# Causal masking of the diagonal score blocks in attention: mask matmuls replaced by spare contraction rows plus a GpSimd select after the exponential

A Trainium2 kernel in raw Bass, reviewed for correctness before it was run.

## The reference

~~~python
import numpy as np
import jax
import jax.numpy as jnp
def _softmax(x, axis=-1):
    return jax.nn.softmax(x, axis=axis)
def _gelu(x):
    return jax.nn.gelu(x, approximate=True)
def _silu(x):
    return jax.nn.silu(x)
def _sigmoid(x):
    return jax.nn.sigmoid(x)
def _layernorm(x, axis=-1, eps=1e-05):
    m = jnp.mean(x, axis=axis, keepdims=True)
    v = jnp.var(x, axis=axis, keepdims=True)
    return (x - m) / jnp.sqrt(v + eps)
def _scatter_add(tgt, idx, src, axis=0):
    return tgt.at[idx].add(src)
def _segment_sum(src, seg, n):
    return jax.ops.segment_sum(src, seg, n)
kernel_name = 'mk_macaron_d1_jaxref_r8_ac6f80'
def setup_inputs(seed: int=0):
    np.random.seed(seed)
    _w = jnp.asarray
    def _L0_attn_setup():
        import math
        import jax, jax.numpy as jnp
        import numpy as np
        D_MODEL = 128
        NUM_HEADS = 16
        NUM_KV_HEADS = 4
        D_HEAD = D_MODEL // NUM_HEADS
        SEQ = 512
        BATCH = 1
        key = jax.random.key(seed)
        ks = jax.random.split(key, 9)
        s = 0.02
        dkv = NUM_KV_HEADS * D_HEAD
        inp = {'qkv': jax.random.normal(ks[0], (BATCH, SEQ, D_MODEL), jnp.float32), 'Wq': jax.random.normal(ks[1], (D_MODEL, D_MODEL), jnp.float32) * s, 'bq': jnp.zeros((D_MODEL,), jnp.float32), 'Wk': jax.random.normal(ks[2], (D_MODEL, dkv), jnp.float32) * s, 'bk': jnp.zeros((dkv,), jnp.float32), 'Wv': jax.random.normal(ks[3], (D_MODEL, dkv), jnp.float32) * s, 'bv': jnp.zeros((dkv,), jnp.float32), 'Wo': jax.random.normal(ks[4], (D_MODEL, D_MODEL), jnp.float32) * s, 'bo': jnp.zeros((D_MODEL,), jnp.float32), 'slopes': jnp.exp2(-jnp.linspace(0.0, 7.0, NUM_HEADS)).astype(jnp.float32)}
        return inp
    _L0_attn_in = _L0_attn_setup()
    def _L0_ffn_setup():
        import jax, jax.numpy as jnp
        import numpy as np
        H = 128
        I = 64
        E = 8
        K = 2
        SI = I * 2
        B, S = (2, 128)
        def _mlp(x, gw, uw, dw):
            return jax.nn.silu(x @ gw.T) * (x @ uw.T) @ dw.T
        key = jax.random.key(seed)
        ks = jax.random.split(key, 9)
        s = 0.02
        return {'x': jax.random.normal(ks[0], (B, S, H), jnp.float32), 'gate_w': jax.random.normal(ks[1], (E, H), jnp.float32) * s, 'lb_bias': jnp.zeros((E,), jnp.float32), 'expert_gate_w': jax.random.normal(ks[2], (E, I, H), jnp.float32) * s, 'expert_up_w': jax.random.normal(ks[3], (E, I, H), jnp.float32) * s, 'expert_down_w': jax.random.normal(ks[4], (E, H, I), jnp.float32) * s, 'shared_gate_w': jax.random.normal(ks[5], (SI, H), jnp.float32) * s, 'shared_up_w': jax.random.normal(ks[6], (SI, H), jnp.float32) * s, 'shared_down_w': jax.random.normal(ks[7], (H, SI), jnp.float32) * s}
    _L0_ffn_in = _L0_ffn_setup()
    _d = {'L0_attn_qkv': _L0_attn_in['qkv'], 'L0_attn_Wq': _L0_attn_in['Wq'], 'L0_attn_bq': _L0_attn_in['bq'], 'L0_attn_Wk': _L0_attn_in['Wk'], 'L0_attn_bk': _L0_attn_in['bk'], 'L0_attn_Wv': _L0_attn_in['Wv'], 'L0_attn_bv': _L0_attn_in['bv'], 'L0_attn_Wo': _L0_attn_in['Wo'], 'L0_attn_bo': _L0_attn_in['bo'], 'L0_attn_slopes': _L0_attn_in['slopes'], 'L0_ffn_gate_w': _L0_ffn_in['gate_w'], 'L0_ffn_lb_bias': _L0_ffn_in['lb_bias'], 'L0_ffn_expert_gate_w': _L0_ffn_in['expert_gate_w'], 'L0_ffn_expert_up_w': _L0_ffn_in['expert_up_w'], 'L0_ffn_expert_down_w': _L0_ffn_in['expert_down_w'], 'L0_ffn_shared_gate_w': _L0_ffn_in['shared_gate_w'], 'L0_ffn_shared_up_w': _L0_ffn_in['shared_up_w'], 'L0_ffn_shared_down_w': _L0_ffn_in['shared_down_w']}
    _x0 = _d['L0_attn_qkv']
    _d['L0_attn_qkv'] = jax.random.normal(jax.random.fold_in(jax.random.key(seed), 1), (4, 1024, 128), dtype=_x0.dtype)
    del _x0
    return _d
def reference(L0_attn_qkv, L0_attn_Wq, L0_attn_bq, L0_attn_Wk, L0_attn_bk, L0_attn_Wv, L0_attn_bv, L0_attn_Wo, L0_attn_bo, L0_attn_slopes, L0_ffn_gate_w, L0_ffn_lb_bias, L0_ffn_expert_gate_w, L0_ffn_expert_up_w, L0_ffn_expert_down_w, L0_ffn_shared_gate_w, L0_ffn_shared_up_w, L0_ffn_shared_down_w):
    def _L0_attn_ref(qkv, Wq, bq, Wk, bk, Wv, bv, Wo, bo, slopes):
        import math
        import jax, jax.numpy as jnp
        import numpy as np
        D_MODEL = 128
        NUM_HEADS = 16
        NUM_KV_HEADS = 4
        D_HEAD = D_MODEL // NUM_HEADS
        SEQ = 512
        BATCH = 1
        B, S, D = qkv.shape
        H, KVH, dh = (NUM_HEADS, NUM_KV_HEADS, D_HEAD)
        G = H // KVH
        scale = 1.0 / math.sqrt(dh)
        q = (qkv @ Wq + bq).reshape(B, S, H, dh).transpose(0, 2, 1, 3)
        k = (qkv @ Wk + bk).reshape(B, S, KVH, dh).transpose(0, 2, 1, 3)
        v = (qkv @ Wv + bv).reshape(B, S, KVH, dh).transpose(0, 2, 1, 3)
        qg = q.reshape(B, KVH, G, S, dh)
        scores = jnp.einsum('bhgqd,bhkd->bhgqk', qg, k) * scale
        rel = jnp.arange(S, dtype=jnp.float32)[None, :] - jnp.arange(S, dtype=jnp.float32)[:, None]
        bias = slopes.reshape(KVH, G, 1, 1) * rel
        causal = jnp.tril(jnp.ones((S, S), dtype=bool))
        bias = jnp.where(causal, bias, -jnp.inf)
        attn = jax.nn.softmax(scores + bias[None], axis=-1)
        out = jnp.einsum('bhgqk,bhkd->bhgqd', attn, v)
        out = out.reshape(B, H, S, dh).transpose(0, 2, 1, 3).reshape(B, S, D)
        return out @ Wo + bo
    def _L0_ffn_ref(x, gate_w, lb_bias, expert_gate_w, expert_up_w, expert_down_w, shared_gate_w, shared_up_w, shared_down_w):
        import jax, jax.numpy as jnp
        import numpy as np
        H = 128
        I = 64
        E = 8
        K = 2
        SI = I * 2
        B, S = (2, 128)
        def _mlp(x, gw, uw, dw):
            return jax.nn.silu(x @ gw.T) * (x @ uw.T) @ dw.T
        b, s, h = x.shape
        xf = x.reshape(-1, h)
        logits = xf @ gate_w.T + lb_bias
        scores = jax.nn.sigmoid(logits.astype(jnp.float32))
        topw, topi = jax.lax.top_k(scores, K)
        topw = (topw / (topw.sum(-1, keepdims=True) + 1e-08)).astype(x.dtype)
        out = jnp.zeros_like(xf)
        for e in range(E):
            m = topi == e
            sel = m.any(axis=-1)
            cnt = m.sum()
            wmean = (topw * m).sum() / jnp.maximum(cnt, 1).astype(topw.dtype)
            y = _mlp(xf, expert_gate_w[e], expert_up_w[e], expert_down_w[e])
            out = out + jnp.where(sel[:, None], y * wmean, jnp.zeros((), x.dtype))
        out = out.reshape(b, s, h)
        out = out + _mlp(x, shared_gate_w, shared_up_w, shared_down_w)
        return out
    x = L0_attn_qkv
    x = x + 0.5 * _L0_ffn_ref(_layernorm(x, axis=-1), L0_ffn_gate_w, L0_ffn_lb_bias, L0_ffn_expert_gate_w, L0_ffn_expert_up_w, L0_ffn_expert_down_w, L0_ffn_shared_gate_w, L0_ffn_shared_up_w, L0_ffn_shared_down_w)
    x = x + _L0_attn_ref(_layernorm(x, axis=-1), L0_attn_Wq, L0_attn_bq, L0_attn_Wk, L0_attn_bk, L0_attn_Wv, L0_attn_bv, L0_attn_Wo, L0_attn_bo, L0_attn_slopes)
    x = x + 0.5 * _L0_ffn_ref(_layernorm(x, axis=-1), L0_ffn_gate_w, L0_ffn_lb_bias, L0_ffn_expert_gate_w, L0_ffn_expert_up_w, L0_ffn_expert_down_w, L0_ffn_shared_gate_w, L0_ffn_shared_up_w, L0_ffn_shared_down_w)
    return x
_drawn_inputs = setup_inputs
def setup_inputs(seed=0):
    import zlib
    import numpy as np
    out = dict(_drawn_inputs(seed))
    spreads = {'L0_attn_bq': (0.0, 0.8),
     'L0_attn_bk': (0.0, 0.8),
     'L0_attn_bv': (0.0, 0.268),
     'L0_attn_bo': (0.0, 0.1),
     'L0_ffn_lb_bias': (0.0, 0.8)}
    factors = {'L0_attn_Wq': 8.0,
     'L0_attn_Wk': 8.0,
     'L0_attn_Wv': 3.293,
     'L0_attn_slopes': 4.059,
     'L0_ffn_gate_w': 8.0,
     'L0_ffn_expert_gate_w': 8.0,
     'L0_ffn_expert_up_w': 8.0,
     'L0_ffn_expert_down_w': 8.0,
     'L0_ffn_shared_gate_w': 8.0,
     'L0_ffn_shared_up_w': 8.0,
     'L0_ffn_shared_down_w': 8.0}
    for name, (base, spread) in spreads.items():
        noise = np.random.default_rng([zlib.crc32(name.encode()), seed]).standard_normal(out[name].shape)
        drawn = base * np.exp(spread * noise) if base else spread * noise
        out[name] = jnp.asarray(drawn.astype(out[name].dtype))
    for name, factor in factors.items():
        out[name] = (out[name] * factor).astype(out[name].dtype)
    return out
~~~

## The kernel before

This version passed the check below.

Parts that the change does not touch are left out, as marked.

~~~python
from collections import namedtuple
from contextlib import ExitStack
import concourse.bass as bass
from concourse import mybir
F32 = mybir.dt.float32
BF16 = mybir.dt.bfloat16
ALU = mybir.AluOpType
ACT = mybir.ActivationFunctionType
AX = mybir.AxisListType
P = 128
BATCH, SEQ, DM = 4, 1024, 128
TILES = BATCH * SEQ // P
GT = 4
GN = GT * P
GROUPS = TILES // GT
HEADS, KVH, DH = 16, 4, 8
HPG = HEADS // KVH
UNITS = BATCH * KVH
EXPERTS, INTER = 8, 64
HT = (EXPERTS * INTER + 2 * INTER) // P
MT = EXPERTS * INTER // P
EPS = 1e-5
LOWEST = -3e38
QSCALE = float(DH) ** -0.5
BIAS_ROWS = 9
RUNS = [(0, 3), (1, 2), (2, 1)]
PARTS = sum(n for _, n in RUNS)
PRODS = DH * PARTS
K1 = BIAS_ROWS + PRODS
K2 = K1 + 2
RG = 64
SLOTS = 2
assert K2 <= RG and HPG == 2 * SLOTS
LOADS = 6
STORES = len(RUNS) + PARTS
HEAD_ORDER = (0, 2, 1, 3)
HALF = 512
QT = HALF // P
STEPS = [(j, kt) for j in range(2) for kt in range(QT * (j + 1))]
NSTEP = len(STEPS)
NEXP = NSTEP * SLOTS
def pass1_pieces():
    pairs = range(0, HPG, SLOTS)
    out = [(1, h, 2, 0, 2 * P, True) for h in pairs]
    out += [(t, h, 1, 0, P * (t + 1), True) for t in (2, 3) for h in HEAD_ORDER]
    out += [(0, h, 4, 0, P, True) for h in pairs]
    out += [(QT, h, 1, 0, HALF, False) for h in HEAD_ORDER]
    out += [(QT + 1, h, 2, HALF, 2 * P, True) for h in pairs]
    out += [(QT + 1, h, 1, 0, HALF, False) for h in HEAD_ORDER]
    for t in (2, 3):
        out += [(QT + t, h, 1, HALF, P * (t + 1), True) for h in HEAD_ORDER]
        out += [(QT + t, h, 1, 0, HALF, False) for h in HEAD_ORDER]
    return out
PIECES = pass1_pieces()
NP1 = len(PIECES)
FIRST_HALF = sum(t < QT for t, *_ in PIECES)
SECOND_STACK = PIECES.index((0, 0, 4, 0, P, True))
PER_STEP = [(2, 1, 0, 0), (0, 1, 1, 0), (0, 2, 2, 1), (0, 2, 0, 0), (0, 3, 0, 0), (0, 2, 0, 1),
# ... lines 59 to 63 left out
RING, SBANK, OBANK = 3, 3, 7
LAG, PR_BUFS = 2, 5
BO_PARTS = 8
WARM_FIRST, WARM_BETWEEN = 3, 3
TILE_ORDER = [(c, i) for c in range(GROUPS) for i in (MT, *range(MT))]
FRONT = (0, 1, 2, 2, 2, 2, 2, 2)
FRONT_END = sum(FRONT)
SEL_AT, TOPS_AT = FRONT_END + 7, FRONT_END + 10
SLOPES_AT = 3
MASK_BUFS, MASK_PARTS = 3, MT
AHEAD = 6
def front_tiles(c):
    return range(sum(FRONT[:c]), sum(FRONT[:c + 1]))
ROWS_BY_ACT = 2
EARLY = [(0, 0), (0, 0), (0, 0), (0, 0), (2, 2), (2, 3), (2, 3), (2, 3)]
# ... lines 79 to 82 left out
EARLY_END = sum(map(sum, EARLY))
TAIL = (3, 3)
LAST_SPLIT = EARLY_END + sum(TAIL) + 3
# ... lines 86 to 92 left out
EARLY_OUT = 6
STATS_STEP = 8
ROWS_READY = 3
FFN_SEMS = ("ve", "rs", "xn", "T", "xA", "gl", "lg", "sig", "sel", "mT", "mk", "md", "hm", "G", "U", "sg", "h", "tot", "tops",
# ... lines 97 to 102 left out
class Chain:
    def __init__(self, eng, sem):
        self.eng, self.sem = eng, sem
        self.base, self.n = 0, 0
    def at(self, base):
        self.base, self.n = base, 0
    def link(self, ins):
        self.n += 1
        ins.then_inc(self.sem, 1)
        self.eng.wait_ge(self.sem, self.base + self.n)
class Ring:
    def __init__(self):
        self.emptied = []
    def take(self, sem, value):
        n = len(self.emptied)
        self.emptied.append((sem, value))
        return n % RING, n
def over_groups(body):
    for c in range(GROUPS):
        body(c, c % 2, c == 0, c == GROUPS - 1)
def over_units(body):
    for i in range(UNITS):
        body(i, i % 2, i == 0, i == UNITS - 1)
def macaron(nc, dram, out):
    ctx = ExitStack()
    with ctx:
        def sb(name, shape, dt=F32):
            return ctx.enter_context(nc.sbuf_tensor(name, shape, dt))
        def sem(name):
            return ctx.enter_context(nc.semaphore(name))
        ps = ctx.enter_context(nc.psum_tensor("ps", [P, 8, 512], F32))
        q_scr = nc.dram_tensor("q_scr", [BATCH, HEADS * DH, PARTS, SEQ], BF16, kind="Internal").ap()
        k_scr = nc.dram_tensor("k_scr", [BATCH, KVH * DH, PARTS, SEQ], BF16, kind="Internal").ap()
        sel_scr = nc.dram_tensor("sel_scr", [EXPERTS, TILES * P], BF16, kind="Internal").ap()
        bias_scr = nc.dram_tensor("bias_scr", [HEADS, BIAS_ROWS, SEQ], BF16, kind="Internal").ap()
        q_units = q_scr.rearrange("b (g h d) r n -> (b g) h (d r) n", g=KVH, h=HPG)
        k_units = k_scr.rearrange("b (g d) r n -> (b g) (d r) n", g=KVH)
        c128 = sb("c128", [P, 8 * P])
        ident = c128[:, 0:P]
        mask_w = sb("mask_w", [P, HALF])
        rank = sb("rank", [P, EXPERTS])
        cb = sb("cb", [P, 7, P], BF16)
        ident_b = cb[:, 0, :]
        spread, mask_kq, mask_qk = cb[:, 1:3, :], cb[:, 3:5, :], cb[:, 5:7, :]
        qpos = sb("qpos", [HEADS, SEQ])
        ones = sb("ones", [P, P])
        mhalf = sb("mhalf", [P, GT])
        wg = sb("wg", [P, HT, P])
        wu = sb("wu", [P, HT, P])
        wd = sb("wd", [P, HT, P])
        wds = sb("wds", [P, HT, P])
        gate_w = sb("gate_w", [P, EXPERTS])
        lb = sb("lb", [P, EXPERTS])
        wq = sb("wq", [P, P])
        wkv = sb("wkv", [P, 2 * KVH * DH])
        wo = sb("wo", [P, P])
        bq = sb("bq", [P, 1])
        bqs = sb("bqs", [P, 1])
        bk = sb("bk", [P, 1])
# ... lines 162 to 205 left out
        mask_last = yT.rearrange("p a n -> p (a n)").bitcast(BF16).rearrange("p (m n) -> p m n", m=MT)
        expert_mask = (mask_first, mask_second, mask_last)
        assert len(expert_mask) == MASK_BUFS
        pr = h_all[:, 0:PR_BUFS, 0:HPG, :]
        masked = h_all[:, 0:2, HPG, :].bitcast(BF16)
        SW = TILES * EXPERTS
        choice = h_all[:, GROUPS - 1, 0:MT, :].rearrange("p a n -> p (a n)")
        lg, sc, *pick = [choice[:, n * SW:n * SW + SW].rearrange("p (t e) -> p t e", e=EXPERTS) for n in range(7)]
        top = [choice[:, 7 * SW + n * TILES:7 * SW + n * TILES + TILES] for n in range(7)]
        at_rows = attn[0:HEADS].rearrange("p u t e -> p (u t e)").bitcast(BF16)\
            .rearrange("p (r n) -> p r n", n=SEQ)
        bias_st = at_rows[:, 0:6, :]
        bias_f = yT[0:HEADS].rearrange("p a n -> p (a n)")
        bias_r = xnT[0:HEADS].rearrange("p a n -> p (a n)")
        small_loads = [(ident, "ident"), (gate_w, "gate_w"), (lb, "lb"), (rank, "rank")]
        const_loads = [(c128[:, P:8 * P], "masks"), (slope[:, 0:1], "slopes"), (qpos, "qpos")]
        ffn_loads = [(wg, "wg"), (wu, "wu")]
        late_loads = [(wd, "wd"), (krows[0:BIAS_ROWS], "krows"), (krows[RG:RG + BIAS_ROWS], "krows"), (bq, "bq"), (bk, "bk"), (bv, "bv"), (bo, "bo"), (wq, "wq"),
                      (wkv, "wkv"), (wo, "wo")]
        s_small = sem("s_small")
        s_w = sem("s_w")
        s_late = sem("s_late")
        s_const = sem("s_const")
        s_x = [sem(f"s_x{c}") for c in range(GROUPS)]
        s_init = sem("s_init")
        s_cb = sem("s_cb")
        s_bst = sem("s_bst")
        s_bdma = sem("s_bdma")
        s_dve = sem("s_dve")
        s_kz = sem("s_kz")
        s_ks0 = sem("s_ks0")
        s_mask = [sem("s_mask_first"), sem("s_mask_second"), sem("s_mask_last")]
        def ffn_sems(n):
            return FfnSems(*[sem(f"f{n}_{name}") for name in FFN_SEMS])
        f1, f2 = ffn_sems(1), ffn_sems(2)
        a_ld = [[sem("a_ld_first_even"), sem("a_ld_first_odd")], [sem("a_ld_second_even"), sem("a_ld_second_odd")]]
        a_vb = sem("a_vb")
        a_in = sem("a_in")
        a_out = sem("a_out")
        a_w = sem("a_w")
        a_wc = sem("a_wc")
        a_wd = [sem("a_wd_first"), sem("a_wd_second")]
        a_sc = sem("a_sc")
        a_ex = sem("a_ex")
        a_pv = sem("a_pv")
        a_ov = sem("a_ov")
        a_on = sem("a_on")
        a_ch = sem("a_ch")
        o_an, o_T, o_aT, o_y, o_x, o_bo = (sem(f"o_{n}") for n in ("an", "T", "aT", "y", "x", "bo"))
        block = ctx.enter_context(nc.Block())
        def xt(c):
            return x[:, bass.ds(c * GT, GT), :]
        def bank(b):
            return ps[:, b, :]
        def out_banks(c):
            if c < EARLY_OUT:
                return 2, 1 if c < EARLY_OUT - 2 else 0
            return ((0, 6), (4, 7))[c - EARLY_OUT]
        def y_bank(qkv, par):
            return 7 - par if qkv else par
        @block.sync
        def _(sp):
            xd = dram["x"].rearrange("(c t p) f -> c p t f", t=GT, p=P)
            def load(names, s):
                for dst, name in names:
                    sp.dma_start(dst[tuple(slice(None) for _ in dst.shape)], dram[name]).then_inc(s, 16)
            sp.dma_start(xt(0), xd[0]).then_inc(s_x[0], 16)
            sp.dma_start(xt(1), xd[1]).then_inc(s_x[1], 16)
# ... lines 274 to 278 left out
            def store_choice(f):
                sp.wait_ge(f.mk, 1)
                rows = sel_scr.rearrange("e (a t p) -> a t e p", a=2, p=P)
                for a in range(2):
                    sp.dma_start(rows[a], selT[:, a, :]).then_inc(f.md, 16)
                sp.wait_ge(f.md, 16 * 2)
            def load_mask(f, c):
# ... lines 286 to 291 left out
            sp.wait_ge(s_bst, 1)
            sp.dma_start(bias_scr[:, 0:2, :], bias_st[:, 0, None, :].broadcast_to([HEADS, 2, SEQ])).then_inc(s_bdma, 16)
            sp.dma_start(bias_scr[:, 2:5, :], bias_st[:, 1:4, :]).then_inc(s_bdma, 16)
            for n in range(2):
                sp.dma_start(bias_scr[:, 5 + 2 * n:7 + 2 * n, :],
                             bias_st[:, 4 + n, None, :].broadcast_to([HEADS, 2, SEQ])).then_inc(s_bdma, 16)
            sp.wait_ge(s_bdma, 16 * 4)
            def store_parts(c, b, half):
                sp.wait_ge(f1.pq, c + 1)
                sp.wait_ge(f1.pk, c + 1)
# ... lines 302 to 305 left out
                for part, products in RUNS:
                    sp.dma_start(q_scr[b, :, r:r + products, n],
                                 qp[:, par, part, None, :].broadcast_to([P, products, GN])).then_inc(dw, 16)
                    for m in range(products):
                        sp.dma_start(k_scr[b, :, r + m, n].rearrange("k (t n) -> t k n", t=GT), kp[:, par, m])\
                            .then_inc(dw, 16)
                    r += products
            def load_stack(i, par, g, half):
                s = a_ld[half][par]
                n = slice(half * HALF, half * HALF + HALF)
                for r in range(2):
                    at, h0 = RG * r, SLOTS * r
                    sp.dma_start(qs[at:at + BIAS_ROWS, par, half, :, :],
                                 bias_scr[HPG * g + h0:HPG * g + h0 + SLOTS, :, n].rearrange("h r n -> r h n"))\
                        .then_inc(s, 16)
                    sp.dma_start(ks[at + BIAS_ROWS:at + K1, par, n], k_units[i, :, n]).then_inc(s, 16)
                    sp.dma_start(qs[at + BIAS_ROWS:at + K1, par, half, :, :],
                                 q_units[i, h0:h0 + SLOTS, :, n].rearrange("h m n -> m h n")).then_inc(s, 16)
            def load_maxima(i, par, j):
                sp.wait_ge(a_wc, 2 * i + j + 1)
                for r in range(2):
                    w = HPG * QT
                    sp.dma_start(qs[RG * r + K1:RG * r + K2, par, j, :, :],
                                 wt[w * r:w * r + w, j, :])\
                        .then_inc(a_wd[j], 16)
            store_choice(f1)
            for c in range(GROUPS):
                load_mask(f1, c)
            sp.wait_ge(s_kz, 1)
            sp.wait_ge(s_ks0, 4)
            store_parts(0, 0, 0)
            sp.wait_ge(f1.dw0, 16 * STORES)
            load_stack(0, 0, 0, 0)
            store_parts(1, 0, 1)
            sp.wait_ge(f1.dw1, 16 * STORES)
            load_stack(0, 0, 0, 1)
            for c in range(2, GROUPS - 1):
                store_parts(c, c // 2, c % 2)
                if c >= GROUPS - 3:
                    load_stack(1, 1, 1, c - (GROUPS - 3))
            load_maxima(0, 0, 0)
            store_parts(GROUPS - 1, BATCH - 1, 1)
            sp.wait_ge(f1.dw0, 16 * STORES * BATCH)
            sp.wait_ge(f1.dw1, 16 * STORES * BATCH)
            def reload(i, g):
                sp.wait_ge(a_ex, NEXP * (i - 2) + SLOTS * 2 * QT)
                load_stack(i, g % 2, g, 0)
                sp.wait_ge(a_ex, NEXP * (i - 1))
                load_stack(i, g % 2, g, 1)
            def unit_loads(i, par, first, last):
                load_maxima(i, par, 1)
                if not last:
# ... lines 358 to 365 left out
            for c in range(GROUPS):
                if c < 2:
                    load_mask(f2, GROUPS - 2 + c)
                sp.wait_ge(f2.x, c + 1)
                sp.dma_start(od[c], xt(c)).then_inc(f2.out, 16)
            sp.wait_ge(f2.out, 16 * GROUPS)
        @block.gpsimd
        def _(pool):
# ... lines 374 to 379 left out
            def clear_keys():
                pool.wait_ge(s_init, 2)
                pool.memset(ks[:, :, :], 1.0).then_inc(s_kz, 1)
                pool.wait_ge(s_kz, 1)
            def rsqrt(c, par, ve_sem, xn_sem, rs_sem):
                pool.wait_ge(ve_sem, c + 1)
                after(pool, xn_sem, c - 1)
                pool.tensor_tensor(rstd[:, par, :], ve[:, par, :], mhalf[:, :], ALU.pow).then_inc(rs_sem, 1)
                pool.wait_ge(rs_sem, c + 1)
            def mask_hidden(f, n, c):
# ... lines 390 to 400 left out
            clear_keys()
            pool.wait_ge(f1.xn, GROUPS)
            for c in range(AHEAD):
                mask_hidden(f1, 0, c)
# ... lines 405 to 417 left out
                    mask_hidden(f1, 0, AHEAD + c)
                if c > 1:
                    split_rest(c - 1, 1 - c % 2)
            split_rest(GROUPS - 1, 1)
            pool.wait_ge(s_late, 16 * len(late_loads))
            pool.wait_ge(f1.rs2, GROUPS)
            pool.wait_ge(f1.xn2, GROUPS)
            def add_bo(n):
                w = TILES // BO_PARTS
                t = slice(n * w, n * w + w)
                pool.tensor_tensor(x[:, t, :], x[:, t, :], bo[:, None, :].broadcast_to([P, w, P]), ALU.add)\
                    .then_inc(o_bo, 1)
            def load_v(i, par):
                after(pool, a_pv, NSTEP * (i - 1))
                pool.tensor_copy(vb[:, par, :, 0:DH], v_all[:, i, :, :]).then_inc(a_vb, 1)
            def values_and_bo(i, par, first, last):
                if not last:
                    load_v(i + 1, 1 - par)
                if i < BO_PARTS:
                    add_bo(i)
            pool.wait_ge(f1.v, GROUPS)
            load_v(0, 0)
            over_units(values_and_bo)
            pool.wait_ge(o_bo, BO_PARTS)
            over_groups(lambda c, par, first, last: rsqrt(c, par, f2.ve, f2.xn, f2.rs))
            for c in range(GROUPS):
                mask_hidden(f2, 1, c)
        @block.scalar
        def _(act):
            copy = ACT.Copy
            for dst, name in small_loads:
                act.dma_start(dst[:, :], dram[name]).then_inc(s_small, 16)
            def constants():
                act.wait_ge(s_init, 2)
                act.wait_ge(s_const, 16 * len(const_loads))
                act.activation(cb[:, :, :], c128[:, 0:7 * P].rearrange("p (a n) -> p a n", n=P), copy).then_inc(s_cb, 1)
                act.activation(mask_w[:, HALF - P:HALF], c128[:, 7 * P:8 * P], copy).then_inc(s_cb, 1)
            def stack_constants():
                act.wait_ge(s_late, 16 * len(late_loads))
                act.activation(bqs[:, :], bq[:, :], copy, scale=QSCALE).then_inc(s_cb, 1)
                act.wait_ge(s_kz, 1)
                for r in range(2):
                    rows = slice(RG * r, RG * r + BIAS_ROWS)
                    for par in range(2):
                        act.activation(ks[rows, par, :], krows[rows, :], copy).then_inc(s_ks0, 1)
                act.wait_ge(s_cb, 3)
            def turned_rows(f, c, par):
                act.wait_ge(f.T, c + 1)
                act.activation(xnT_all[:, c, :], bank(7 * par), copy).then_inc(f.xA, 1)
            def ffn_up(f, load_constants, turned):
                def silu(k, b):
                    act.wait_ge(f.G, k + 1)
                    after(act, f.h, k - 1)
                    act.activation(sg[:, b, :], bank(3 + b), ACT.Silu).then_inc(f.sg, 1)
                def front(c, par, first, last):
                    if c >= turned:
                        turned_rows(f, c, par)
# ... lines 475 to 487 left out
            def ffn_down(f, qkv):
                def rows(c, par):
                    after(act, f.Tb, c)
                    act.wait_ge(f.nm, c + 1)
# ... lines 492 to 495 left out
                def xn_T(c, par):
                    act.wait_ge(f.Tb, c + 1)
                    after(act, f.K, c - 1)
                    act.activation(xnT[:, par, :], bank(3), copy).then_inc(f.xTb, 1)
                def qk(c, par):
                    act.wait_ge(f.Q, c + 1)
# ... lines 502 to 508 left out
                    act.activation(kp[:, par, 0, :], ps[:, 4, P:2 * P], ACT.Identity, bias=bk[:, 0:1])
                    act.activation(kf[:, :], ps[:, 4, P:2 * P], ACT.Identity, bias=bk[:, 0:1]).then_inc(f.kf, 1)
                def body(c, par, first, last):
                    xn_T(c, par)
                    if c + 1 < ROWS_BY_ACT:
# ... lines 514 to 518 left out
            def out_evac(i, j):
                act.wait_ge(a_pv, NSTEP * i + (QT if j == 0 else NSTEP))
                after(act, a_on, 2 * i + j - 1)
                act.activation(osb[:, j, :], bank(OBANK), copy).then_inc(a_ov, 1)
            def attention():
                def body(i, par, first, last):
                    for s, (j, kt) in enumerate(STEPS):
                        lo = max(0, kt - QT * j) * P
                        after(act, a_pv, NSTEP * i + s - PR_BUFS + 1)
                        for p in range(SLOTS):
                            m = SLOTS * s + p
                            act.wait_ge(a_sc, NEXP * i + m + 1)
                            b = SBANK + 2 * p
                            act.activation(pr[:, (NSTEP * i + s) % PR_BUFS, p:HPG:SLOTS, lo:HALF], ps[:, b:b + 2, lo:HALF], ACT.Exp)\
                               .then_inc(a_ex, 1)
                            if p == 0 and s == EV1_STEP and not first:
                                out_evac(i - 1, 1)
# ... lines 536 to 541 left out
            def last_outputs():
                for c in range(EARLY_OUT, GROUPS):
                    act.wait_ge(o_T, c + 1)
                    after(act, o_y, c - 1)
                    act.activation(yT[:, c % 2, :], bank(out_banks(c)[0]), copy).then_inc(o_aT, 1)
            ffn_up(f1, True, 0)
            stack_constants()
# ... lines 549 to 554 left out
        def _(dve):
            V = ALU
            def slope_parts():
                ch = Chain(dve, s_dve)
                dve.wait_ge(s_const, 16 * len(const_loads))
                for part in range(3):
                    ch.link(dve.tensor_copy(sparts[:, part:part + 1], slope[:, part:part + 1]))
# ... lines 562 to 587 left out
            def ln_stats(c, par, ch, s_ve):
# ... lines 589 to 595 left out
                ch.link(ins)
                dve.tensor_scalar(ve[:, par, :], mv[:, par, :, 1], EPS, None, V.add).then_inc(s_ve, 1)
            def ln_apply(c, par, s_rs, s_T, s_xn):
                after(dve, s_T, c)
# ... lines 600 to 604 left out
            LN_LINKS = 2
# ... lines 606 to 609 left out
            def ffn_up(f, first_ffn, ch, rows_ready):
                TOP_LINKS = 17
# ... lines 612 to 624 left out
                def finish(c, par):
                    dve.wait_ge(f.gl, c + 1)
                    if first_ffn and c == 0:
                        dve.wait_ge(s_small, 16 * len(small_loads))
                    dve.tensor_tensor(lg[:, bass.ds(c * GT, GT), :],
                                      ps[:, 1 + par, 0:GT * EXPERTS].rearrange("p (t e) -> p t e", t=GT),
                                      lb[:, None, :].broadcast_to([P, GT, EXPERTS]), V.add).then_inc(f.lg, 1)
                def front(c, par, first, last):
                    if not last and c + 1 >= rows_ready:
                        statistics(c + 1, 1 - par)
# ... lines 635 to 689 left out
                def scale_down():
                    dve.wait_ge(f.tops, 1)
                    dve.wait_ge(s_late, 16 * len(late_loads))
                    t2 = ps[:, 1, 0:2 * EXPERTS].rearrange("p (w e) -> p w e", w=2)
                    ch.link(dve.tensor_scalar(wmean[:, 1, :], t2[:, 1, :], 1.0, None, V.max))
# ... lines 695 to 701 left out
                    for i in range(MT):
                        dve.tensor_scalar(wds[:, i, :], wd[:, i, :], wrow[:, i:i + 1], None, V.mult)
                    dve.tensor_scalar(wds[:, MT, :], wd[:, MT, :], 0.5, None, V.mult).then_inc(f.wds, 1)
                slopes = []
                if not rows_ready:
# ... lines 707 to 719 left out
            def ffn_down(f, qkv):
                ch = Chain(dve, f.ch_down)
                SPLIT_LINKS = 2
# ... lines 723 to 734 left out
                def row_shift(c, par):
                    dve.wait_ge(f.rs2, c + 1)
                    after(dve, f.xn2, c - 1)
                    dve.scalar_tensor_tensor(out=shift[:, par, :], in0=mv[:, par, :, 0], scalar=-1.0,
                                             in1=rstd[:, par, :], op0=V.mult, op1=V.mult).then_inc(f.nm, 1)
                def values(c, b, half):
                    dve.wait_ge(f.V, c + 1)
                    dve.wait_ge(f.kf, c + 1)
# ... lines 743 to 772 left out
            def reduce(i, n):
                t, h, per, k0, w, diag = PIECES[n]
                done = NP1 * i + n + 1
                b, at = ring.take(a_out, done)
                dve.wait_ge(a_in, at + 1)
                if w == P:
                    m = mx[:, :, 0, 0, h:h + SLOTS]
# ... lines 780 to 794 left out
            def rows_out(i, par, j):
                b, at = ring.take(a_wc, 2 * i + j + 1)
                dve.wait_ge(a_in, at + 1)
                after(dve, a_wd[j], 32 * i)
                dve.tensor_copy(wt[:, j, :], ps[0:2 * HPG * QT, b, 0:P // 2].bitcast(BF16)).then_inc(a_wc, 1)
            def maxima(i, j):
                dve.wait_ge(a_out, NP1 * i + (NP1 if j else FIRST_HALF))
                m = mx[:, 0, 0]
                if j:
# ... lines 804 to 829 left out
            def attention(last_split, ch):
                def beside_last_unit(s):
                    if s == 0:
                        dve.wait_ge(o_bo, BO_PARTS)
                        gather(0)
                        gather(1)
# ... lines 836 to 850 left out
                def normalise(i, j):
                    b, at = ring.take(a_on, 2 * i + j + 1)
                    after(dve, a_on, 2 * i + j)
                    dve.wait_ge(a_in, at + 1)
                    o = bank(b).rearrange("p (m e) -> p m e", m=QT * HPG)
                    links.link(dve.reciprocal(rden[:, :], o[:, :, DH]))
# ... lines 857 to 865 left out
                START_LINKS = 3
                UNIT_LINKS = 2 + 3
                def body(i, par, first, last):
                    links.at(START_LINKS + UNIT_LINKS * i - (0 if first else 1))
                    for s in range(NSTEP):
# ... lines 871 to 902 left out
        def _(pe):
            def mm(o, l, r, start=True, stop=True):
                return pe.matmul(o, l, r, start=start, stop=stop, skip_group_check=True)
            def turn(src, b):
# ... lines 907 to 909 left out
            def up(f, k):
# ... lines 911 to 913 left out
                after(pe, f.sg, k - 1)
                mm(bank(3 + b), wg[:, tile, :], xT).then_inc(f.G, 1)
                after(pe, f.h, k - 1)
                mm(bank(5 + b), wu[:, tile, :], xT).then_inc(f.U, 1)
            def logits(f, c, par):
                pe.wait_ge(f.xA, c + 1)
# ... lines 920 to 924 left out
            def rows_T(f, c, par):
                pe.wait_ge(f.xn, c + 1)
                after(pe, f.xA, c - 1)
                turn(lambda t: xn[:, t, :], 7 * par).then_inc(f.T, 1)
            def ffn_up(f, done):
                def front(c, par, first, last):
                    if c < done:
                        return
# ... lines 933 to 939 left out
                    if c == 1:
                        pe.wait_ge(s_w, 16 * len(ffn_loads))
                    if done and c == 2:
                        pe.wait_ge(o_x, EARLY_OUT + 1)
                    for k in front_tiles(c):
                        up(f, k)
                def choice_T():
                    pe.wait_ge(s_cb, 2)
                    pe.wait_ge(f.sel, 1)
                    o = ps[:, 2, 0:P].bitcast(BF16)
# ... lines 950 to 965 left out
            def ffn_down(f, qkv):
                def early_pieces(some):
                    for n in some:
# ... lines 969 to 973 left out
                        piece(0, n)
                def down(c, par, transpose=False):
                    pe.wait_ge(f.hm, MASK_PARTS * (c + 1))
                    after(pe, f.x, c - 1)
                    if c == 1:
                        pe.wait_ge(f.h, len(TILE_ORDER))
                    for t in range(GT):
                        if transpose and t == GT // 2:
# ... lines 982 to 989 left out
                def project(c, par):
                    pe.wait_ge(f.xTb, c + 1)
                    after(pe, f.qf, c)
                    mm(bank(5), wq[:, :], xnT[:, par, :]).then_inc(f.Q, 1)
                    w = KVH * DH
                    after(pe, f.v, c)
# ... lines 996 to 1002 left out
                def xn_T(c):
                    pe.wait_ge(f.xn2, c + 1)
                    after(pe, f.xTb, c)
                    turn(lambda t: xn[:, t, :], 3).then_inc(f.Tb, 1)
                def body(c, par, first, last):
                    if not last:
                        down(c + 1, 1 - par, qkv and not first)
# ... lines 1010 to 1043 left out
                    mm(o[:, :, w - P:w], spread[at:at + RG, 0, :], mask[:, 0], start=False)
                    ins = mm(o[:, :, w - RG:w], spread[at:at + RG, 1, :], mask[:, 1, :, RG:P], start=False)
                ins.then_inc(a_in, 1)
            def maxima_T(i, j):
                b = slot(a_wc, 2 * i + j + 1)
                pe.wait_ge(a_w, 2 * i + j + 1)
                pe.transpose(ps[0:2 * HPG * QT, b, 0:P // 2].bitcast(BF16), wb.rearrange("p r m s t -> p (r m s t)"),
                             ident_b).then_inc(a_in, 1)
            def out_T(i, j):
                b = slot(a_on, 2 * i + j + 1)
                pe.wait_ge(a_ov, 2 * i + j + 1)
                turn(lambda t: osb[:, j, t * P:(t + 1) * P], b).then_inc(a_in, 1)
            def score(i, s, p, par):
                j, kt = STEPS[s]
                lo = max(0, kt - QT * j) * P
                diag = kt >= QT * j
                after(pe, a_ex, NEXP * i + SLOTS * s + p - 1)
                for r in range(2):
                    at = RG * r
                    ins = mm(ps[:, SBANK + 2 * p + r, lo:HALF], ks[at:at + K2, par, kt * P:(kt + 1) * P],
                             qs[at:at + K2, par, j, p, lo:HALF], stop=not diag)
                if diag:
                    for half, w in enumerate((RG, P)):
                        for r in range(2):
                            rows = slice(RG * r, RG * r + RG)
                            ins = mm(ps[:, SBANK + 2 * p + r, lo:lo + w], spread[rows, half, :],
                                     mask_kq[rows, half, 0:w], start=False)
                ins.then_inc(a_sc, 1)
            def times_v(i, s, par):
                j, kt = STEPS[s]
                lo = max(0, kt - QT * j) * P
                last = kt == QT * (j + 1) - 1
                pe.wait_ge(a_ex, NEXP * i + SLOTS * (s + 1))
                if s == 0:
                    pe.wait_ge(a_vb, i + 1)
                if kt == 0:
                    after(pe, a_ov, 2 * i + j)
                for h in range(HPG):
                    ins = mm(ps[32 * h:32 * h + 32, OBANK, lo:HALF], vb[:, par, kt, :],
                             pr[:, (NSTEP * i + s) % PR_BUFS, h, lo:HALF],
                             start=(kt == 0), stop=last)
                ins.then_inc(a_pv, 1)
            def attention():
                def next_stack(i, par, half):
                    pe.wait_ge(a_ld[half][1 - par], 8 * LOADS * (i + 3 if par else i + 2))
                pe.wait_ge(a_ld[1][0], 16 * LOADS)
                for n in range(EARLY_END + sum(TAIL), NP1):
                    piece(0, n)
                pe.wait_ge(a_wd[0], 32)
                for p in range(SLOTS):
                    score(0, 0, p, 0)
                def body(i, par, first, last):
                    def pieces(s, k):
                        for n in () if last else part(s, k):
                            if n == 0:
                                next_stack(i, par, 0)
                            if n == SECOND_STACK:
                                next_stack(i, par, 1)
                            piece(i + 1, n)
                    for s in range(NSTEP):
                        pieces(s, 0)
                        if s + 1 == QT:
                            pe.wait_ge(a_wd[1], 32 * (i + 1))
                        if s + 1 == NSTEP and not last:
                            pe.wait_ge(a_wd[0], 32 * (i + 2))
# ... lines 1109 to 1144 left out
            def attention_T(c):
                pe.wait_ge(o_an, c + 1)
                after(pe, o_aT, min(c, EARLY_OUT))
                turn(lambda t: sg[:, c % 2, t * P:(t + 1) * P], out_banks(c)[0]).then_inc(o_T, 1)
            def out_product(c):
                pe.wait_ge(o_aT, c + 1)
# ... lines 1151 to 1172 left out
            keep_running(WARM_FIRST)
            pe.wait_ge(s_small, 16 * len(small_loads))
            ffn_up(f1, 0)
            pe.wait_ge(s_late, 16 * len(late_loads))
            ffn_down(f1, True)
            attention()
            ffn_up(f2, 2)
            ffn_down(f2, False)
def kernel(L0_attn_qkv, L0_attn_Wq, L0_attn_bq, L0_attn_Wk, L0_attn_bk, L0_attn_Wv, L0_attn_bv, L0_attn_Wo,
           L0_attn_bo, L0_attn_slopes, L0_ffn_gate_w, L0_ffn_lb_bias, L0_ffn_expert_gate_w, L0_ffn_expert_up_w,
           L0_ffn_expert_down_w, L0_ffn_shared_gate_w, L0_ffn_shared_up_w, L0_ffn_shared_down_w):
    import numpy as np
    import concourse.bacc as bacc
    from concourse.bass_utils import run_bass_kernel_spmd
    def arr(a):
        return np.ascontiguousarray(np.asarray(a))
    at = np.arange(P)
    ident = np.eye(P)
    future_k = np.where(at[None, :] > at[:, None], -1e30, 0.0)
    masks = np.zeros((P, 7 * P), np.float32)
    for n, (block, half) in enumerate([(m, half) for m in (ident, future_k.T, future_k) for half in range(2)]):
        rows = block[RG * half:RG * half + RG]
        masks[:, P * n:P * (n + 1)] = np.concatenate([rows, rows], 0)
    masks[:, 6 * P:7 * P] = future_k
    pos = np.arange(SEQ, dtype=np.float32)
    krows = np.ones((BIAS_ROWS, SEQ), np.float32)
    krows[[0, 5, 7]] = pos - pos % 8
    krows[[1, 6, 8]] = pos % 8
    def up(experts, shared):
        w = np.concatenate([arr(experts).reshape(EXPERTS * INTER, DM), arr(shared)], 0)
        return arr(w.T.reshape(DM, HT, P))
    down = np.concatenate([arr(L0_ffn_expert_down_w).transpose(0, 2, 1).reshape(EXPERTS * INTER, DM),
                           arr(L0_ffn_shared_down_w).T], 0)
    data = {
        "x": arr(L0_attn_qkv).reshape(BATCH * SEQ, DM),
        "slopes": arr(L0_attn_slopes).reshape(HEADS, 1),
        "ident": ident.astype(np.float32), "masks": masks,
        "rank": arr(np.broadcast_to(np.arange(EXPERTS, 0, -1, dtype=np.float32), (P, EXPERTS))), "krows": krows, "qpos": arr(np.broadcast_to(pos, (HEADS, SEQ))),
        "gate_w": arr(arr(L0_ffn_gate_w).T),
        "lb": arr(np.broadcast_to(arr(L0_ffn_lb_bias), (P, EXPERTS))),
        "bq": arr(L0_attn_bq).reshape(DM, 1),
        "bk": arr(np.tile(arr(L0_attn_bk), GT)).reshape(P, 1),
        "bv": arr(np.broadcast_to(arr(L0_attn_bv), (P, KVH * DH))),
        "bo": arr(np.broadcast_to(arr(L0_attn_bo), (P, DM))),
        "wg": up(L0_ffn_expert_gate_w, L0_ffn_shared_gate_w),
        "wu": up(L0_ffn_expert_up_w, L0_ffn_shared_up_w),
        "wd": arr(down.reshape(HT, P, DM).transpose(1, 0, 2)),
        "wq": arr(L0_attn_Wq), "wkv": arr(np.concatenate([arr(L0_attn_Wk), arr(L0_attn_Wv)], 1)),
        "wo": arr(L0_attn_Wo),
    }
    nc = bacc.Bacc("TRN2", target_bir_lowering=False, num_devices=1)
    dram = {n: nc.dram_tensor(f"in_{n}", a.shape, F32, kind="ExternalInput").ap() for n, a in data.items()}
    out = nc.dram_tensor("out", (BATCH * SEQ, DM), F32, kind="ExternalOutput").ap()
# ... lines 1226 to 1229 left out
~~~

## The change

The four mask matmuls that each diagonal `score` call issues are removed from TensorE. The five contraction rows left free in each 64-row stack now hold a coarse staircase mask, so the score matmul itself pushes most future keys to -1e30. GpSimd then zeroes the remaining triangle in the exponentiated block with `affine_select`, before the value product reads it. The row statistics of the second feed-forward that belong to the last unit are interleaved with these selects so that GpSimd does not delay them.

~~~diff
--- before.py
+++ after.py
@@ -27,8 +27,9 @@
 PARTS = sum(n for _, n in RUNS)
 PRODS = DH * PARTS
 K1 = BIAS_ROWS + PRODS
 K2 = K1 + 2
+EDGES = 64 - K2
 RG = 64
 SLOTS = 2
 assert K2 <= RG and HPG == 2 * SLOTS
 LOADS = 6
@@ -38,8 +39,10 @@
 QT = HALF // P
 STEPS = [(j, kt) for j in range(2) for kt in range(QT * (j + 1))]
 NSTEP = len(STEPS)
 NEXP = NSTEP * SLOTS
+DIAG = [s for s, (j, kt) in enumerate(STEPS) if kt >= QT * j]
+NMASK = len(DIAG) * SLOTS
 def pass1_pieces():
     pairs = range(0, HPG, SLOTS)
     out = [(1, h, 2, 0, 2 * P, True) for h in pairs]
     out += [(t, h, 1, 0, P * (t + 1), True) for t in (2, 3) for h in HEAD_ORDER]
@@ -136,15 +139,17 @@
         sel_scr = nc.dram_tensor("sel_scr", [EXPERTS, TILES * P], BF16, kind="Internal").ap()
         bias_scr = nc.dram_tensor("bias_scr", [HEADS, BIAS_ROWS, SEQ], BF16, kind="Internal").ap()
         q_units = q_scr.rearrange("b (g h d) r n -> (b g) h (d r) n", g=KVH, h=HPG)
         k_units = k_scr.rearrange("b (g d) r n -> (b g) (d r) n", g=KVH)
-        c128 = sb("c128", [P, 8 * P])
+        c128 = sb("c128", [P, 6 * P])
+        edge_f = sb("edge_f", [2 * EDGES, P])
+        edge_b = sb("edge_b", [2 * EDGES, P], BF16)
         ident = c128[:, 0:P]
         mask_w = sb("mask_w", [P, HALF])
         rank = sb("rank", [P, EXPERTS])
-        cb = sb("cb", [P, 7, P], BF16)
+        cb = sb("cb", [P, 5, P], BF16)
         ident_b = cb[:, 0, :]
-        spread, mask_kq, mask_qk = cb[:, 1:3, :], cb[:, 3:5, :], cb[:, 5:7, :]
+        spread, mask_qk = cb[:, 1:3, :], cb[:, 3:5, :]
         qpos = sb("qpos", [HEADS, SEQ])
         ones = sb("ones", [P, P])
         mhalf = sb("mhalf", [P, GT])
         wg = sb("wg", [P, HT, P])
@@ -217,9 +222,9 @@
         bias_st = at_rows[:, 0:6, :]
         bias_f = yT[0:HEADS].rearrange("p a n -> p (a n)")
         bias_r = xnT[0:HEADS].rearrange("p a n -> p (a n)")
         small_loads = [(ident, "ident"), (gate_w, "gate_w"), (lb, "lb"), (rank, "rank")]
-        const_loads = [(c128[:, P:8 * P], "masks"), (slope[:, 0:1], "slopes"), (qpos, "qpos")]
+        const_loads = [(c128[:, P:6 * P], "masks"), (edge_f, "edges"), (slope[:, 0:1], "slopes"), (qpos, "qpos")]
         ffn_loads = [(wg, "wg"), (wu, "wu")]
         late_loads = [(wd, "wd"), (krows[0:BIAS_ROWS], "krows"), (krows[RG:RG + BIAS_ROWS], "krows"), (bq, "bq"), (bk, "bk"), (bv, "bv"), (bo, "bo"), (wq, "wq"),
                       (wkv, "wkv"), (wo, "wo")]
         s_small = sem("s_small")
@@ -229,8 +234,10 @@
         s_x = [sem(f"s_x{c}") for c in range(GROUPS)]
         s_init = sem("s_init")
         s_cb = sem("s_cb")
         s_bst = sem("s_bst")
+        s_eb = sem("s_eb")
+        s_edge = sem("s_edge")
         s_bdma = sem("s_bdma")
         s_dve = sem("s_dve")
         s_kz = sem("s_kz")
         s_ks0 = sem("s_ks0")
@@ -246,8 +253,9 @@
         a_wc = sem("a_wc")
         a_wd = [sem("a_wd_first"), sem("a_wd_second")]
         a_sc = sem("a_sc")
         a_ex = sem("a_ex")
+        a_mk = sem("a_mk")
         a_pv = sem("a_pv")
         a_ov = sem("a_ov")
         a_on = sem("a_on")
         a_ch = sem("a_ch")
@@ -338,8 +346,17 @@
             load_stack(0, 0, 0, 0)
             store_parts(1, 0, 1)
             sp.wait_ge(f1.dw1, 16 * STORES)
             load_stack(0, 0, 0, 1)
+            sp.wait_ge(s_eb, 1)
+            for par in range(2):
+                for r in range(2):
+                    rows = slice(RG * r + K2, RG * r + RG)
+                    k_dst = ks[rows, par, :].rearrange("e (t n) -> e t n", n=P)
+                    q_dst = qs[rows, par].rearrange("e j h (t n) -> e (j h t) n", n=P)
+                    sp.dma_start(k_dst, edge_b[0:EDGES, None, :].broadcast_to([EDGES, SEQ // P, P])).then_inc(s_edge, 16)
+                    sp.dma_start(q_dst, edge_b[EDGES:2 * EDGES, None, :].broadcast_to([EDGES, 2 * SLOTS * QT, P]))\
+                        .then_inc(s_edge, 16)
             for c in range(2, GROUPS - 1):
                 store_parts(c, c // 2, c % 2)
                 if c >= GROUPS - 3:
                     load_stack(1, 1, 1, c - (GROUPS - 3))
@@ -429,18 +446,33 @@
                     .then_inc(o_bo, 1)
             def load_v(i, par):
                 after(pool, a_pv, NSTEP * (i - 1))
                 pool.tensor_copy(vb[:, par, :, 0:DH], v_all[:, i, :, :]).then_inc(a_vb, 1)
-            def values_and_bo(i, par, first, last):
-                if not last:
-                    load_v(i + 1, 1 - par)
-                if i < BO_PARTS:
-                    add_bo(i)
+            def mask_diagonal(i, s):
+                j, kt = STEPS[s]
+                lo = (kt - QT * j) * P
+                for p in range(SLOTS):
+                    block = pr[:, (NSTEP * i + s) % PR_BUFS, p:HPG:SLOTS, lo:lo + P]
+                    pool.wait_ge(a_ex, NEXP * i + SLOTS * s + p + 1)
+                    pool.affine_select(out=block, in_=block, pattern=[[0, SLOTS], [1, P]], compare_op=ALU.is_ge,
+                                       fill=0.0, base=0, channel_multiplier=-1).then_inc(a_mk, 1)
+            def attention_unit(i, par, first, last):
+                for s in DIAG:
+                    mask_diagonal(i, s)
+                    if s == QT - 1:
+                        if not last:
+                            load_v(i + 1, 1 - par)
+                        if i < BO_PARTS:
+                            add_bo(i)
+                    if last and 0 <= s - STATS_STEP < ROWS_READY:
+                        rsqrt(s - STATS_STEP, (s - STATS_STEP) % 2, f2.ve, f2.xn, f2.rs)
             pool.wait_ge(f1.v, GROUPS)
             load_v(0, 0)
-            over_units(values_and_bo)
+            pool.wait_ge(s_const, 16 * len(const_loads))
+            over_units(attention_unit)
             pool.wait_ge(o_bo, BO_PARTS)
-            over_groups(lambda c, par, first, last: rsqrt(c, par, f2.ve, f2.xn, f2.rs))
+            for c in range(ROWS_READY, GROUPS):
+                rsqrt(c, c % 2, f2.ve, f2.xn, f2.rs)
             for c in range(GROUPS):
                 mask_hidden(f2, 1, c)
         @block.scalar
         def _(act):
@@ -449,10 +481,11 @@
                 act.dma_start(dst[:, :], dram[name]).then_inc(s_small, 16)
             def constants():
                 act.wait_ge(s_init, 2)
                 act.wait_ge(s_const, 16 * len(const_loads))
-                act.activation(cb[:, :, :], c128[:, 0:7 * P].rearrange("p (a n) -> p a n", n=P), copy).then_inc(s_cb, 1)
-                act.activation(mask_w[:, HALF - P:HALF], c128[:, 7 * P:8 * P], copy).then_inc(s_cb, 1)
+                act.activation(edge_b[:, :], edge_f[:, :], copy).then_inc(s_eb, 1)
+                act.activation(cb[:, :, :], c128[:, 0:5 * P].rearrange("p (a n) -> p a n", n=P), copy).then_inc(s_cb, 1)
+                act.activation(mask_w[:, HALF - P:HALF], c128[:, 5 * P:6 * P], copy).then_inc(s_cb, 1)
             def stack_constants():
                 act.wait_ge(s_late, 16 * len(late_loads))
                 act.activation(bqs[:, :], bq[:, :], copy, scale=QSCALE).then_inc(s_cb, 1)
                 act.wait_ge(s_kz, 1)
@@ -1055,25 +1088,26 @@
                 turn(lambda t: osb[:, j, t * P:(t + 1) * P], b).then_inc(a_in, 1)
             def score(i, s, p, par):
                 j, kt = STEPS[s]
                 lo = max(0, kt - QT * j) * P
-                diag = kt >= QT * j
                 after(pe, a_ex, NEXP * i + SLOTS * s + p - 1)
-                for r in range(2):
-                    at = RG * r
-                    ins = mm(ps[:, SBANK + 2 * p + r, lo:HALF], ks[at:at + K2, par, kt * P:(kt + 1) * P],
-                             qs[at:at + K2, par, j, p, lo:HALF], stop=not diag)
-                if diag:
-                    for half, w in enumerate((RG, P)):
-                        for r in range(2):
-                            rows = slice(RG * r, RG * r + RG)
-                            ins = mm(ps[:, SBANK + 2 * p + r, lo:lo + w], spread[rows, half, :],
-                                     mask_kq[rows, half, 0:w], start=False)
+                if s in DIAG:
+                    spans = [(RG, lo, lo + P), (K2, lo + P, HALF)]
+                else:
+                    spans = [(K2, lo, HALF)]
+                for rows, q0, q1 in spans:
+                    for r in range(2):
+                        if q0 < q1:
+                            at = RG * r
+                            ins = mm(ps[:, SBANK + 2 * p + r, q0:q1], ks[at:at + rows, par, kt * P:(kt + 1) * P],
+                                     qs[at:at + rows, par, j, p, q0:q1])
                 ins.then_inc(a_sc, 1)
             def times_v(i, s, par):
                 j, kt = STEPS[s]
                 lo = max(0, kt - QT * j) * P
                 last = kt == QT * (j + 1) - 1
+                if s in DIAG:
+                    pe.wait_ge(a_mk, NMASK * i + SLOTS * (DIAG.index(s) + 1))
                 pe.wait_ge(a_ex, NEXP * i + SLOTS * (s + 1))
                 if s == 0:
                     pe.wait_ge(a_vb, i + 1)
                 if kt == 0:
@@ -1089,8 +1123,9 @@
                 pe.wait_ge(a_ld[1][0], 16 * LOADS)
                 for n in range(EARLY_END + sum(TAIL), NP1):
                     piece(0, n)
                 pe.wait_ge(a_wd[0], 32)
+                pe.wait_ge(s_edge, 16 * 8)
                 for p in range(SLOTS):
                     score(0, 0, p, 0)
                 def body(i, par, first, last):
                     def pieces(s, k):
@@ -1188,13 +1223,15 @@
         return np.ascontiguousarray(np.asarray(a))
     at = np.arange(P)
     ident = np.eye(P)
     future_k = np.where(at[None, :] > at[:, None], -1e30, 0.0)
-    masks = np.zeros((P, 7 * P), np.float32)
-    for n, (block, half) in enumerate([(m, half) for m in (ident, future_k.T, future_k) for half in range(2)]):
+    masks = np.zeros((P, 5 * P), np.float32)
+    for n, (block, half) in enumerate([(m, half) for m in (ident, future_k) for half in range(2)]):
         rows = block[RG * half:RG * half + RG]
         masks[:, P * n:P * (n + 1)] = np.concatenate([rows, rows], 0)
-    masks[:, 6 * P:7 * P] = future_k
+    masks[:, 4 * P:5 * P] = future_k
+    edges = np.array([(P * (n + 1) + EDGES // 2) // (EDGES + 1) for n in range(EDGES)])[:, None]
+    edge_rows = np.concatenate([np.where(at >= edges, -1e30, 0.0), np.where(at < edges, 1.0, 0.0)], 0)
     pos = np.arange(SEQ, dtype=np.float32)
     krows = np.ones((BIAS_ROWS, SEQ), np.float32)
     krows[[0, 5, 7]] = pos - pos % 8
     krows[[1, 6, 8]] = pos % 8
@@ -1206,9 +1243,9 @@
     data = {
         "x": arr(L0_attn_qkv).reshape(BATCH * SEQ, DM),
         "slopes": arr(L0_attn_slopes).reshape(HEADS, 1),
         "ident": ident.astype(np.float32), "masks": masks,
-        "rank": arr(np.broadcast_to(np.arange(EXPERTS, 0, -1, dtype=np.float32), (P, EXPERTS))), "krows": krows, "qpos": arr(np.broadcast_to(pos, (HEADS, SEQ))),
+        "edges": edge_rows.astype(np.float32), "rank": arr(np.broadcast_to(np.arange(EXPERTS, 0, -1, dtype=np.float32), (P, EXPERTS))), "krows": krows, "qpos": arr(np.broadcast_to(pos, (HEADS, SEQ))),
         "gate_w": arr(arr(L0_ffn_gate_w).T),
         "lb": arr(np.broadcast_to(arr(L0_ffn_lb_bias), (P, EXPERTS))),
         "bq": arr(L0_attn_bq).reshape(DM, 1),
         "bk": arr(np.tile(arr(L0_attn_bk), GT)).reshape(P, 1),
~~~

## The check

The check is the build for the chip, then a run in the instruction-level simulator with its race detector on. The run must end, and the outputs must be finite and agree with the reference within bounds. The ways it can end:

A. it passes
B. a data race: two accesses to the same memory (SBUF, PSUM or DRAM) that nothing orders, a PSUM bank conflict among them
C. a semaphore race: a wait that different increments can meet, or an increment or clear that is not ordered with a wait and can change what the wait sees
D. deadlock or hang: instructions wait on each other for ever, whether the build finds the cycle, the simulator stops, or the run times out
E. NaN or inf turns up in an output or on the way
F. wrong values: finite, but they differ from the reference by more than the check allows
G. a read of memory that was never written or still holds another tile's data, or an access out of bounds
H. the build refuses the kernel: no space, an operand or instruction that the hardware rules do not allow, or a check of the builder such as low-precision accumulation
I. the chip stops the program with an error

## The review, before the run

**Numerics of the exponential (least trusted place).** K1 = 9 + 48 = 57, K2 = 59 and EDGES = 5. The edges are 21, 43, 64, 85 and 107. A score [k, q] gets -1e30 only if some edge satisfies q < e <= k. Future keys inside one segment therefore reach `ACT.Exp` unmasked. The widest segments are 21..42 and 85..106, so k - q can be 21.

The ALiBi term is positive for future keys. The largest slope is 1 × 4.059, so the bias there reaches 85.2. The subtracted maximum is the causal one and does not cover these keys. fp32 exp overflows near 88.7, so a score difference s(q,k) - m above about 3.5 gives inf.

Wq and Wk have scale 0.16, so q and k elements have a spread near 1.8 before their biases. Score differences then spread by about 5. Head 0 has 2 such pairs per 128-tile over 32 tiles, 64 in all, and roughly a fifth should overflow. Distance 20 (bias 81.2) adds several more. The old code put -1e30 on every future key, so its exponent stayed at or below about zero.

The inf is written into `pr`, and `affine_select` later fills it with 0. If that is a true select, the value product never sees it and the output is right. If the simulator refuses a non-finite instruction result, the run stops at the exponential. The staircase serves no purpose except to keep this exponential finite, and its margin is too small for these slopes.

**Select geometry.** The pattern `[[0, SLOTS], [1, P]]` with `channel_multiplier=-1` gives q - k, kept when >= 0. This is correct for [key, query] blocks.

**`pr` hand-over.** ACT writes, Pool waits `a_ex` at NEXP*i + 2s + p + 1, and PE waits `a_mk`. DIAG = [0,1,2,3,8,9,10,11], so NMASK = 16, matching two increments per diagonal step. Reuse of the buffer waits `a_pv`, which follows the select. Pool on p = 0 and ACT on p = 1 interleave by head but touch disjoint bytes.

**Edge rows.** Four iterations with two DMAs each give 8 × 16 = 128, equal to `pe.wait_ge(s_edge, 16 * 8)`. SP has already waited `s_kz` for the memset and `s_eb` for `edge_b`. Rows 59..63 and 123..127 do not meet `load_stack` (0..56) or `load_maxima` (57..58). The shapes [5,8,128] and [5,16,128] match, and both parities are covered. Any alias of `qs` in the omitted declarations cannot be ruled out.

**PSUM.** A diagonal step writes lo:lo+P with 64 rows, then lo+P:HALF with 59. The second start clears written-bits over the bank but not data (the Trainium skill, "PSUM — Partial Sum Buffer"), and nothing accumulates afterwards. At lo = 384 the second span is empty, and `ins` is still the r = 1 matmul. The two row groups use different banks.

**Constants.** `masks` shrinks to 5P columns. `spread` takes slots 1:3, `mask_qk` takes 3:5 and `mask_w` takes 5P:6P, all consistent. `s_cb` still receives three increments, and `s_const` waits scale with `len(const_loads)`. SBUF use falls.

**Deadlock.** `load_v(i + 1)` at step 3 waits only for PV of unit i-1. In the last unit, `rsqrt(0..2)` sits after the masks of steps 8, 9 and 10. `rsqrt(2)` needs `f2.ve` 3 and `f2.xn` 1 before mask 11 can run. This is safe if VectorE makes them without waiting for PV step 11. STATS_STEP = 8 and the two-deep `mv` suggest that it does, but the relevant lines are omitted.

**Build.** The select is a plain SBUF-to-SBUF GpSimd instruction. No operand rule appears to be broken.

Chances: A 0.32, B 0.06, C 0.01, D 0.08, E 0.47, F 0.02, G 0.02, H 0.01, I 0.01.

Forecast: E

## The result

The version produced NaN or inf.

~~~text
NonfiniteError: dt.float32@ps_set+1536:[[4096, 128], [1, 1024]]_acted has 1 nonfinite elements, 0.000762939453125%
~~~

## Why

**Where it stopped.** The message names `ps_set+1536` with 1024 elements on each of 128 partitions. A PSUM bank holds 512 fp32, so offset 1536 is bank 3 (`SBANK`), and 1024 elements cover banks 3 and 4 from column 0. That matches the activation over `ps[:, b:b + 2, lo:HALF]` with `p == 0` and `lo == 0`. One element of 131072 is the printed 0.000762939453125 %.

Steps 0 and 4 to 8 have `lo == 0`. Steps 4 to 7 hold only past keys. A future key can enter a full-width block only at step 0 or step 8. The message does not say which of the two it was, nor which unit.

**The arithmetic.** K1 = 9 + 48 = 57 and K2 = 59, so `EDGES = 64 - K2` is 5. The edges are 21, 43, 64, 85 and 107. A future key gets -1e30 only if an edge lies in (q, k]. Within 21..42 and 85..106 a key can be 21 positions ahead of its query with no mask.

The ALiBi rows give that key a bias of slope × (k - q). The largest slope is 1 × 4.059, so the bias reaches 85.2. The subtracted maximum covers causal keys only. fp32 exp overflows near 88.7, so a content score about 3.5 above the row maximum is enough to give inf. With `p == 0` the two heads of a unit are 0 and 2 of its group. In group 0, head 0 has slope 4.059 and head 2 about 2.1, so head 0 is the likely source.

The earlier version added `mask_kq` to every future key in PSUM before `ACT.Exp`. The new version issues only the `spans` matmuls and zeroes the triangle afterwards with `pool.affine_select`. That repairs the value only after the exponential has already overflowed.

**Lines that have no part in it.** The `s_edge`, `s_eb` and `a_mk` counts, the smaller `c128` and `cb`, and the interleaved `rsqrt` calls do not affect the exponent.

**Repair.** None is shown. Moving the edges cannot narrow the widest gap: five edges make six segments, and six segments of 21 cover only 126 of 128 positions, so some segment is at least 22 wide.

- The repair best supported by the evidence is to put back the four mask matmuls with `mask_kq` on diagonal steps, and drop the select and the edge rows. The earlier version passed in that form. It undoes the change.
- A smaller repair that keeps the design is a constant negative bias, such as -40, on every `ACT.Exp` of the attention (not run). Numerator and denominator scale alike, because `o[:, :, DH]` is divided out. The margin rises from about 3.5 to about 43. This still depends on the range of the data.

**Not settled.** The message says nonfinite. Inf rather than NaN is inferred from the arithmetic. Whether the remaining code would have passed after this point is unknown.

## On a chip

Probably little harm: the code overwrites the offending triangle of `pr` with 0.0 before `times_v` reads it, so an inf there would vanish if the select is a true select. That rests on the code alone. The Trainium skill's ScalarE page ("ScalarE: Activation LUTs") says out-of-range inputs are clamped, but does not give what exp returns just past overflow, and no chip run is shown.

## The review in hindsight

The review was right, in letter and in cause. The deciding step was to list the five edges, find that "k - q can be 21", and multiply that distance by the largest slope after scaling, 4.059. It then noticed that "the subtracted maximum is the causal one and does not cover these keys". Those lines show an exponent margin of about 3.5 before any run.

One estimate is loose. "Roughly a fifth should overflow" compares a plain score difference with 3.5, but m is a maximum over causal keys and so lies at or above the query's own score. The true share should be lower. The run stopped at one element of one instruction and does not test the count.

It left open whether a value that is later overwritten would still stop the run. The result answers that: it does.

## What to carry to other kernels

When a mask moves from before an exponential to after it, bound the exponent of every element that is now unmasked, using the largest slope or bias in the actual inputs, and remember that a maximum taken over allowed positions does not cover the others. A later select does not protect the instruction that produced the inf, because this check stopped at the activation itself. For a coarse mask, compute the widest gap it leaves, multiply that gap by the steepest slope, and add how far a score can rise above the subtracted maximum. Here the bias alone, 85.2, was still under the limit of 88.7.
